# A change to a kernel

A Trainium2 kernel in raw Bass. Each change is traced through the code before it is run; then its result is given, and at the end why.

## The inputs

The reference program's inputs, by name, type and shape:

~~~text
L0_attn_representations: float32 [2, 1024, 128]
L0_attn_Wc: float32 [1280, 128]
L0_attn_bc: float32 [1280]
L0_attn_Wo: float32 [128, 1024]
L0_attn_bo: float32 [128]
L0_ffn_Wg: float32 [8, 128]
L0_ffn_W1: float32 [8, 256, 128]
L0_ffn_W2: float32 [8, 256, 128]
L0_ffn_W3: float32 [8, 128, 256]
L1_attn_a_params: float32 [64]
L1_attn_B_w: float32 [128, 128]
L1_attn_C_w: float32 [128, 128]
L1_attn_D: float32 [128]
L1_ffn_gate_w: float32 [8, 128]
L1_ffn_expert_bias: float32 [8]
L1_ffn_w1: float32 [8, 128, 352]
L1_ffn_w2: float32 [8, 352, 128]
L1_ffn_w3: float32 [8, 128, 352]
L2_attn_Wqkv: float32 [384, 128]
L2_attn_Wproj: float32 [128, 128]
L2_attn_bproj: float32 [128]
L2_ffn_tile_sigs: float32 [8, 32]
L2_ffn_W: float32 [8, 128, 128]
L2_ffn_b: float32 [8, 128]
L3_attn_weight_q: float32 [128, 128]
L3_attn_weight_k: float32 [128, 128]
L3_attn_weight_v: float32 [128, 128]
L3_attn_theta: float32 [128]
L3_ffn_Wg: float32 [128, 8]
L3_ffn_bg: float32 [8]
L3_ffn_W1: float32 [8, 128, 512]
L3_ffn_b1: float32 [8, 512]
L3_ffn_W2: float32 [8, 512, 128]
L3_ffn_b2: float32 [8, 128]
~~~

## The kernel

This version passes the check below. Parts that the changes do not touch are left out, as marked.

~~~python
from contextlib import ExitStack
import numpy as np
import concourse.bass as bass
from concourse import mybir
ALU = mybir.AluOpType
ACT = mybir.ActivationFunctionType
AX = mybir.AxisListType
F32 = mybir.dt.float32
BF16 = mybir.dt.bfloat16
U32 = mybir.dt.uint32
T = 2048
NT = T // 128
# ... lines 13 to 60 left out
ORDER_A = {
# ... lines 62 to 73 left out
    "vector": (
# ... lines 75 to 77 left out
        "gated.0 qk.2.0 qk.2.0 gated.0 qk.2.1 gated.0 rows.0 qk.2.1 max0 gated.0 rows.0 qk.2.1 rows.0 gated.0 rows.0 "
        "gated.0 gated.0 qk.3.0 rows.0 rows.0 gated.0 gated.0 rows.0 qk.3.0 rows.0 gated.0 gated.0 rows.0 rows.0 max0 "
        "qk.3.0 max0 rows.0 rows.0 max0 max0 gated.1 max0 gated.1 qk.3.1 rows.1 v.6 max0 max0 gated.1 gated.1 max0 "
        "v.2 max0 gated.1 rows.1 gated.1 rows.1 qk.3.1 max0 max0 rows.1 rows.1 max0 gated.1 v.2 max0 max0 qk.3.1 "
        "rows.1 gated.1 max0 max0 gated.1 gated.1 rows.1 gather.0 gather.0 gated.1 gated.1 rows.1 rows.1 rows.1 v.0 "
        "v.0 rows.1 rows.1 "),
    "scalar": (
# ... lines 85 to 92 left out
        "hout.1 xout.1 hout.1 silu.1 silu.1 hout.1 max0 v.0 hout.1 hout.1 v.0 gather.0 gather.0 "),
    "gpsimd": (
        "ln.0.0 ln.0.1 bias0 bias0 bias0 ln.0.3 ln.0.2 route.0 route.0 route.0 route.0 route.1 route.1 route.1 "
        "route.1 gather.0 gather.0 gather.0 gather.0 gather.0 gather.0 gather.0 gather.0 max0 "),
    "sync": (
        "qk.0.0 qk.0.1 qk.1.0 xrows.0 xrows.0 xrows.0 qk.1.1 xrows.0 xrows.0 xrows.0 max0 xrows.0 xrows.0 store.0 "
        "xrows.0 qk.2.0 xrows.0 store.0 xrows.0 xrows.0 store.0 store.0 store.0 xrows.1 xrows.1 store.0 xrows.1 "
        "store.0 store.0 xrows.1 store.0 xrows.1 store.0 store.0 store.0 qk.2.1 xrows.1 xrows.1 xrows.1 qk.3.0 "
        "store.1 xrows.1 xrows.1 xrows.1 store.1 store.1 store.1 store.1 store.1 xrows.1 store.1 store.1 max0 store.1 "
        "store.1 qk.3.1 store.1 store.1 "),
# ... lines 103 to 135 stand in the diff
}
ORDER_C = {
    "tensor": (
        "tail0 tables tables tables tables end0.2 xturn.2 xturn.2 tables up.2 xturn.2 up.2 tail0 tail0 tail0 tail0 "
        "ln.1.2 xturn.2 end0.3 up.2 up.2 down.2 up.2 up.2 ln.1.3 down.2 route.3 xturn.2 up.2 up.2 down.2 rec.0 up.2 "
# ... lines 141 to 162 left out
    "vector": (
        "tail0 tables tables end0.2 tables tables tail0 tail0 end0.2 ln.1.2 tables tail0 tables tail0 tables end0.3 "
        "tables end0.3 tables ln.1.3 gated.2 gated.2 tables gated.2 tables gated.2 tables gated.2 tables gated.2 "
# ... lines 166 to 168 left out
        "gated.3 gated.3 gated.3 gated.3 gather.2 end1.0 gated.3 ln.2.0 gated.3 gated.3 gated.3 rec.2 rec.2 gather.2 "
# ... lines 170 to 172 left out
        "tile.7 rec.3 rec.3 ffn2.0 ffn2.0 rec.3 ffn2.0 ffn2.0 tile.5 ffn2.0 ffn2.0 rec.3 tile.6 tile.6 gather.3 rec.3 "
        "ffn2.1 ffn2.1 end1.2 ffn2.1 ln.2.2 ffn2.1 end2.0 ffn2.1 tile.7 end2.0 ffn2.1 ln.3.0 ffn2.1 tile.7 tile.8 "
        "ffn2.1 tile.8 gather.3 l3start tile.9 end1.3 ffn2.2 ffn2.2 tile.9 ln.2.3 end2.1 ffn2.2 tile.10 ffn2.2 tile.8 "
# ... lines 176 to 178 left out
        "att3.0 tile.14 rows.4 end2.2 att3.0 ln.3.2 att3.0 tile.14 rows.4 att3.1 att3.0 tile.15 tile.15 rows.4 att3.1 "
        "rows.4 end2.3 end2.3 ln.3.3 att3.1 rows.4 route.5 att3.1 att3.1 route.5 rows.4 route.5 att3.1 att3.1 rows.4 "
        "att3.1 att3.1 rows.4 att3.1 att3.2 att3.2 att3.3 att3.3 att3.2 att3.2 rows.5 rows.5 end3.0 rows.5 att3.3 "
        "rows.5 rows.5 att3.2 rows.5 rows.5 rows.5 att3.2 att3.3 att3.3 att3.3 end3.1 att3.3 att3.3 att3.3 att3.3 "
        "end3.2 end3.3 tail0 tail0 "),
    "scalar": (
        "silu0 silu0 xout.2 xout.2 xout.2 ln.1.2 ln.1.2 silu.2 silu.2 silu.2 ln.1.3 silu.2 silu.2 xout.2 rows.2 "
        "silu.2 ln.1.3 rows.2 xout.2 silu.2 silu.2 route.3 rows.2 silu.2 rows.2 silu.2 xout.2 xout.2 silu.2 silu.2 "
        "xout.2 silu.2 rows.2 xout.2 route.3 route.3 silu.2 rows.2 silu.2 route.3 silu.2 silu.2 rows.2 xout.2 route.3 "
        "silu.2 rows.2 silu.2 xout.2 silu.2 xout.2 silu.2 rows.2 silu.2 silu.2 rows.2 silu.2 rows.2 xout.3 rows.2 "
        "silu.3 silu.3 xout.3 silu.3 xout.3 rows.3 silu.3 xout.3 silu.3 silu.3 rows.3 xout.3 silu.3 silu.3 gather.2 "
        "xout.3 silu.3 silu.3 xout.3 rows.3 rows.3 silu.3 silu.3 ln.2.0 gather.2 silu.3 silu.3 xout.3 ln.2.0 tile.0 "
        "rows.3 silu.3 rows.3 xout.3 xout.3 tile.1 silu.3 tile.0 silu.3 rows.3 tile.2 tile.1 ln.2.1 xout.3 rows.3 "
        "tile.2 ln.2.1 tile.3 silu.3 silu.3 silu.3 tile.4 tile.3 silu.3 rows.3 xout.3 tile.5 tile.0 silu.3 tile.4 "
        "silu.3 rows.3 silu.3 tile.1 tile.6 tile.5 rows.3 rows.3 tile.2 tile.7 tile.3 tile.6 tile.7 ffn2.0 tile.4 "
        "gather.3 ln.2.2 ln.2.2 tile.5 tile.8 tile.9 ffn2.1 gather.3 tile.8 tile.7 tile.6 tile.10 ln.3.0 tile.9 "
# ... lines 195 to 198 left out
        "hout.4 hout.4 att3.2 att3.3 xout.5 xout.5 hout.5 hout.5 xout.5 hout.5 att3.1 hout.5 hout.5 hout.5 gather.4 "
        "xout.5 xout.5 gather.4 hout.5 hout.5 xout.5 hout.5 hout.5 hout.5 hout.5 xout.5 xout.5 hout.5 hout.5 hout.5 "
        "hout.5 att3.2 gather.5 att3.3 gather.5 tail0 tail0 tail0 tail0 tail0 tail0 tail0 "),
    "gpsimd": (
        "clear2 ln.1.2 ln.1.3 route.3 route.3 route.3 route.3 gather.2 gather.2 gather.2 gather.2 gather.2 gather.2 gather.2 "
        "gather.2 ln.2.0 tile.0 tile.0 tile.0 tile.1 ln.2.1 tile.1 tile.1 tile.2 tile.2 tile.0 tile.2 tile.3 tile.3 "
        "tile.3 tile.4 tile.1 tile.4 tile.4 tile.2 tile.5 tile.3 tile.5 tile.5 tile.6 tile.6 tile.6 gather.3 gather.3 "
        "gather.3 tile.4 gather.3 tile.7 tile.5 gather.3 tile.7 tile.7 ln.2.2 gather.3 gather.3 gather.3 ln.3.0 "
# ... lines 207 to 209 left out
        "route.5 gather.4 gather.4 gather.4 gather.4 gather.4 gather.4 gather.4 gather.4 gather.5 gather.5 gather.5 "
        "gather.5 gather.5 gather.5 gather.5 gather.5 "),
# ... lines 212 to 224 left out
    def then_inc(self, *_):
        return self
class Engine:
    def __init__(self, e=None):
        self.e, self.past = e, {}
    def wait_ge(self, sem, value):
        if self.e is not None and self.past.get(id(sem), 0) < value:
            self.e.wait_ge(sem, value)
            self.past[id(sem)] = value
    def mm(self, o, l, r, start=True, stop=True):
        return self.e.matmul(o, l, r, start=start, stop=stop) if self.e else Nothing()
    def tr(self, o, i, idn):
        return self.e.transpose(o, i, idn) if self.e else Nothing()
# ... lines 238 to 261 left out
    def acp(self, o, a):
        return self.e.copy(o, a) if self.e else Nothing()
# ... lines 264 to 274 left out
    def scatter(self, rows, index, i):
        if not self.e:
            return Nothing()
        return self.e.indirect_dma_start(rows, bass.IndirectOffsetOnAxis(ap=index, axis=0), i, None)
    def gather(self, o, rows, index):
        if not self.e:
            return Nothing()
        return self.e.indirect_dma_start(o, None, rows, bass.IndirectOffsetOnAxis(ap=index, axis=0))
# ... lines 283 to 290 left out
class Marks:
    def __init__(self, sem):
        self.new, self.sems, self.place, self.bank, self.known = sem, {}, {}, {}, False
# ... lines 294 to 316 left out
    def take(self, ring):
        i = self.turn.get(ring, 0)
        self.turn[ring] = i + 1
        return ring[i % len(ring)]
    def vacant(self, b):
        return self.sem(f"bank{b}_empty"), self.n.get(f"bank{b}_full", 0)
    def filled(self, b, *keys):
        name = f"bank{b}_full"
        self.n[name] = self.n.get(name, 0) + 1
        self.named(name, self.n[name], keys)
        for k in keys:
            self.bank[k] = b
        return self.sem(name), 1
    def emptied(self, key, *keys):
        name, n = self.place[key]
        self.named(name.replace("full", "empty"), n, keys)
        return self.sem(name.replace("full", "empty")), 1
# ... lines 334 to 340 left out
    words, after = iter(side.split()), -1
# ... lines 342 to 370 left out
def _program(nc, A, out, ctx):
# ... lines 372 to 377 left out
    take, vacant, filled, emptied, bank = marks.take, marks.vacant, marks.filled, marks.emptied, marks.bank
    ps = ctx.enter_context(nc.psum_tensor("ps", [128, 8, CW], F32))
# ... lines 380 to 392 left out
    identb = cb[:, 0:128]
# ... lines 394 to 397 left out
    def v3(ap, k):
        return ap.rearrange("p (t k) -> p t k", k=k)
# ... lines 400 to 415 left out
    nsp = sm(96).bitcast(BF16)
# ... lines 417 to 430 left out
    on_sb = sb("on_sb", [128, 1024])
# ... lines 432 to 436 left out
    mT = sb("mT", [48, 2 * 128], BF16)
    wA = sb("wA", [128, 1280 + 1024])
# ... lines 439 to 470 left out
    w2l = on_sb[:, :]
# ... lines 472 to 482 left out
    bp2 = [wA[:, MISC_N + 128 + 64 * i:MISC_N + 192 + 64 * i].bitcast(BF16) for i in range(3)]
    btmp = wA[:, MISC_N:MISC_N + 128]
    MISC_E = MISC_COLS["b2"][0]
    def M(name):
        o_, n_ = MISC_COLS[name]
        return wA[:, o_:o_ + n_]
# ... lines 489 to 514 left out
    early = {"xin": [osb_[:, 256 * k:256 * k + 256] for k in range(3)],
             "hid": [on_sb[:, 512 * k:512 * k + 512] for k in range(2)],
# ... lines 517 to 521 left out
        ring = (early if J < FIRST[2] else late)["xin1" if name == "xin" and FIRST[2] <= J < FIRST[4] else name]
# ... lines 523 to 533 left out
    def cols(c):
        return slice(CW * c, CW * c + CW)
# ... lines 536 to 546 left out
        g, pr, hf, _ = SCHED[8 * u]
        return g, hf, pr, 1024 * (g // 4) + 512 * hf
    def searched(i):
        done = min(i + sum(j < i for j in EARLY), 16 * (NBL - 1))
        to = min(i + 1 + sum(j <= i for j in EARLY), 16 * (NBL - 1))
# ... lines 552 to 557 stand in the diff
        every = [(k, i) for k in range(COPIES[q]) for i in range(8)]
        n = 1 if q == 2 else 4
# ... lines 560 to 565 stand in the diff
            buf = lnbuf(layer, c)
            b = take(ring[0])
            pe.wait_ge(*vacant(b))
            pe.wait_ge(*at(ln_by(layer, c), layer, c, "normed"))
            if layer == 0 and c == 0:
                pe.wait_ge(*at("const_in", 1))
            for j in range(4):
                ins = pe.tr(ps[:, b, 128 * j:128 * j + 128], buf[:, 128 * j:128 * j + 128], ident)
            ins.then_inc(*filled(b, ("xnT", layer, c)))
        def split_transposes(n, c0, key):
            g24 = v3(gsp, 24)[:, c0 // 128:c0 // 128 + n, :]
            b = take(ring[0])
            pb = ps[:, b, :].bitcast(BF16)
            pe.wait_ge(*vacant(b))
            pe.wait_ge(*at("split_dve", *key))
            for j in range(n):
                ins = pe.tr(pb[0:24, 128 * j:128 * j + 128], g24[:, j, :], identb)
            ins.then_inc(*filled(b, ("splitT", *key)))
        def qk(c, ty):
            b = take(ring[0])
            pe.wait_ge(*vacant(b))
            pe.wait_ge(*at("xn", 0, c))
            pe.wait_ge(*at("wa0_in", 0))
            pe.mm(ps[:, b, :], wA[:, 128 * ty:128 * ty + 128], xnT[:, cols(c)]).then_inc(*filled(b, ("qk", c, ty)))
            yield
        def v(i):
            pe.wait_ge(*at("xn", 0, i // 4))
            for hf in range(2):
                b = take(ring[0])
                pe.wait_ge(*vacant(b))
                pe.wait_ge(*at("bias0_pool", "done"))
                pe.mm(ps[:, b, :], xnT[:, 128 * i:128 * i + 128], wA[:, 256 + 512 * hf:768 + 512 * hf], stop=False)
                pe.mm(ps[:, b, :], spread0[0:96, :], bvp[0:96, 512 * hf:512 * hf + 512], start=False).then_inc(
                    *filled(b, ("vps", i, hf)))
                yield
# ... lines 601 to 607 stand in the diff
                r = slice(64 * a, 64 * a + 64)
                b = banks[a] if len(banks) > 1 else banks[0] + a
                for n in range(2):
                    ins = pe.mm(ps[64 * n:64 * n + 64, b, :],
                                Qs[r, s, 2 * pr + a, 128 * qt + 64 * n:128 * qt + 64 * n + 64],
                                Ks[r, s, pr, 512 * hk:512 * hk + 512])
                if len(banks) > 1:
                    ins.then_inc(*filled(b, ("mx", B, m, a)))
            if len(banks) == 1:
                ins.then_inc(*filled(banks[0], ("mx", B, m)))
        def max_rows(B, b):
            k = B % 2
# ... lines 620 to 626 stand in the diff
                max_pair(0, m, (b0, take(ring[0])))
                yield
            max_rows(0, take(ring[0]))
        def pv(i):
            g, pr, hf, kt = SCHED[i]
            tile = 8 * (g // 4) + kt
            if kt == 0:
                pe.wait_ge(*vacant(6))
                pe.wait_ge(*vacant(7))
            pe.wait_ge(*at("exp", i))
            for n in range(2):
                r = slice(64 * n, 64 * n + 64)
                for a in range(2):
                    h = 4 * (g % 4) + 2 * pr + a
                    ins = pe.mm(ps[64 * a:64 * a + 64, 6 + n, :],
                                V0[r, 1024 * tile + 64 * h:1024 * tile + 64 * h + 64],
                                Ps[r, i % NP, 512 * a:512 * a + 512], start=kt == 0, stop=kt == 7)
                if kt == 7:
                    ins.then_inc(*filled(6 + n, ("pvd" if n else "pvd_low", i)))
            if kt < 7:
                ins.then_inc(*up(("pvd", i)))
        def unit_tail(u, k):
            if u < 0 or u >= 32:
                return
            g, hf, pr, c0 = unit(u)
# ... lines 652 to 657 stand in the diff
                                         psum_sb[:, 1024 * (u % 2):1024 * (u % 2) + 1024],
                                         Ps[:, (8 * u + 6) % NP, :], Ps[:, (8 * u + 7) % NP, :])):
                    for a in range(2):
                        r = 64 * (n % 2) + 32 * a
# ... lines 662 to 679 stand in the diff
                pe.wait_ge(*vacant(b))
            pe.wait_ge(*at("v", 15, 1))
# ... lines 682 to 687 stand in the diff
                    r = slice(64 * a, 64 * a + 64)
                    for n in range(2):
                        ins = pe.mm(ps[64 * n:64 * n + 64, b0 + a, :],
                                    Ks[r, s, pr, 128 * kt + 64 * n:128 * kt + 64 * n + 64],
                                    Qs[r, s, 2 * pr + a, 512 * hf:512 * hf + 512])
                ins.then_inc(*filled(b0, ("st", i)))
                pairs = searched(i)
                for p in pairs[:1]:
                    max_pair(*p, (take(ring[0]),))
# ... lines 697 to 699 left out
                for p in pairs[1:]:
                    max_pair(*p, (take(ring[0]),))
                if rows_of(i, AFTER[i >= 16]):
                    max_rows(rows_of(i, AFTER[i >= 16]), take(ring[0]))
# ... lines 704 to 713 left out
        def combine(layer, c, a):
            b = take(ring[0])
            pe.wait_ge(*vacant(b))
            pe.wait_ge(*at("gated", layer, c))
            for j in range(4):
                ins = pe.tr(ps[:, b, 128 * j:128 * j + 128], a[:, 128 * j:128 * j + 128], ident)
            ins.then_inc(*filled(b, ("delta", layer, c)))
        def end0(c):
            for _ in range(2 if under_attention(1, c) else 0):
                yield
            blend(0, c, acc_sb[:, cols(c)], *at("end0", c, "joined"))
        def blend(layer, c, a, *ready):
            b = take(ring[0])
            pe.wait_ge(*vacant(b))
            pe.wait_ge(*ready)
            for j in range(4):
                ins = pe.tr(ps[:, b, 128 * j:128 * j + 128], a[:, 128 * j:128 * j + 128], ident)
            ins.then_inc(*filled(b, ("delta", layer, c)))
        def end1(c):
            blend(1, c, bb_[c % 2], *at("s1", c))
        def end2(c):
            b = take(ring[0])
            pe.wait_ge(*vacant(b))
            pe.wait_ge(*at("tile", 4 * c + 3))
            pe.wait_ge(*at("tile", 4 * c + 2))
            pe.mm(ps[:, b, :], wA[:, 384:512], oT2[c % 2]).then_inc(*filled(b, ("proj2", c)))
            yield
            combine(2, c, acc_sb[:, 1024:1536])
        def tables():
            for k, (l, r) in enumerate(((M("bw"), C("ft")), (M("bw"), C("jft")), (C("fi"), M("cw")),
                                        (C("fij"), M("cw")))):
                b = take(ring[0])
                pe.wait_ge(*vacant(b))
                pe.wait_ge(*at("misc_in", 0))
                pe.wait_ge(*at("const2_in", 0))
                pe.mm(ps[:, b, 0:128], l, r).then_inc(*filled(b, ("mat", k)))
                yield
            b = take(ring[0])
            pe.wait_ge(*vacant(b))
            pe.mm(ps[:, b, 0:1], C("sm")[0:64, :], M("asc")[0:64, :]).then_inc(*filled(b, ("omega", 0)))
        def rec(c):
# ... lines 755 to 757 left out
            for k, w_ in enumerate((wt, wjt)):
                b = take(ring[0])
                pe.wait_ge(*vacant(b))
                pe.mm(ps[:, b, :], w_, x_).then_inc(*filled(b, ("bu", c, k)))
                yield
            b = take(ring[0])
            pe.wait_ge(*vacant(b))
            pe.wait_ge(*at("rec_dve", c, "states"))
            pe.mm(ps[:, b, :], gt_, bb_[c % 2], stop=False)
            pe.mm(ps[:, b, :], gjt, bj_[c % 2], start=False).then_inc(*filled(b, ("y1", c)))
        def position():
            b = take(ring[0])
            pe.wait_ge(*vacant(b))
            pe.wait_ge(*at("pos_dve", "signs"))
            pe.wait_ge(*at("late_in", 0))
            for j in range(8):
                ins = pe.mm(ps[:, b, 8 * j:8 * j + 8], pe_sb[:, 128 * j:128 * j + 128], b8[0:32, 0:8])
            ins.then_inc(*filled(b, ("pscore", 0)))
            yield
            split_transposes(8, 0, ("pos",))
        def ffn2(c):
            x_ = slice(CW * (c % 2), CW * (c % 2) + CW)
            pe.wait_ge(*at("xn", 2, c))
            pe.wait_ge(*at("gT", "pos"))
            for e8 in range(NE + 1):
                if e8 < NE:
                    b = take(ring[0])
                    pe.wait_ge(*vacant(b))
                    pe.mm(ps[:, b, :], cb_late[:, 128 * e8:128 + 128 * e8], gTT2[:, x_]).then_inc(
                        *filled(b, ("spread", c, e8)))
                    if e8:
                        yield
                if e8 == 1:
                    pe.wait_ge(*vacant(5))
                if e8 >= 1:
                    p = e8 - 1
                    pe.wait_ge(*at("xb", c, p))
                    pe.mm(ps[:, 5, :], w2l[:, 128 * p:128 * p + 128],
# ... lines 796 to 800 left out
            for i in range(3):
                ins = pe.mm(ps[:, 5, :], bp2[i], gTT2[:, x_], start=False, stop=i == 2)
            ins.then_inc(*filled(5, ("ffn", 2, c)))
        def tile(i):
            k = i % 2
            b = take(ring[0])
            pe.wait_ge(*vacant(b))
            pe.wait_ge(*at("xn", 2, i // 4))
            pe.mm(ps[:, b, 0:384], xnT[:, 128 * i:128 * i + 128], wA[:, 0:384]).then_inc(*filled(b, ("qkv", i)))
            yield
            b = take(ring[0])
            pe.wait_ge(*vacant(b))
            pe.wait_ge(*at(f"tile{k}_pool", i, "out"))
            pe.tr(ps[:, b, 0:128], ot2[k], ident).then_inc(*filled(b, ("tileT", i)))
        def att3(c):
# ... lines 816 to 819 left out
            for k, w_ in enumerate(("wq", "wk")):
                b = take(ring[0])
                pe.wait_ge(*vacant(b))
                pe.mm(ps[:, b, :], M(w_), xnT[:, cols(c)]).then_inc(*filled(b, ("qk3", c, k)))
                yield
            b = take(ring[0])
            pe.wait_ge(*vacant(b))
            for j in range(4):
                i0 = CW * c + 128 * j
                ins = pe.mm(ps[:, b, 128 * j:128 * j + 128], xnT[:, i0:i0 + 128], M("wv"))
            ins.then_inc(*filled(b, ("v3", c)))
            yield
            for jb in range(nb + 1):
                if jb < nb:
                    i0 = max(0, 128 * jb - o_)
                    b = take(ring[0])
                    pe.wait_ge(*vacant(b))
                    pe.wait_ge(*at("qk3_sb", c, 1))
                    pe.mm(ps[:, b, i0:512], kT3[:, 128 * jb:128 * jb + 128], qT3[:, o_ + i0:o_ + 512]).then_inc(
                        *filled(b, ("sc3", c, jb)))
                    yield
                if jb == 1:
                    pe.wait_ge(*vacant(5))
                    pe.wait_ge(*at("v3_sb", c))
                if jb >= 1:
# ... lines 845 to 847 left out
                    pe.mm(ps[:, 5, i0:512], v3_[:, 128 * pj:128 * pj + 128], scb[pj % 4][:, i0:512], start=pj == 0,
                          stop=pj == nb - 1).then_inc(
                        *(filled(5, ("pv3", c, pj)) if pj == nb - 1 else up(("pv3", c, pj))))
# ... lines 851 to 853 left out
        def route(q):
            layer, h = GROUPS[q]
            n = 8 * COPIES[q]
            b = take(ring[0])
            pe.wait_ge(*vacant(b))
# ... lines 859 to 861 left out
            for j in range(8):
                i0 = 1024 * h + 128 * j
                ins = pe.mm(ps[:, b, 8 * j:8 * j + 8], xnT[:, i0:i0 + 128],
                            (wg0, M("wg1"), None, M("wg3"))[layer])
            ins.then_inc(*filled(b, ("gscore", q)))
# ... lines 867 to 869 left out
            pe.wait_ge(*vacant(b))
            pe.wait_ge(*(at("route_dve", q, "chosen") if q != 2 else at("route_pool", q, "chosen")))
            pe.mm(ps[:, b, 0:8 * n], below, ohs[:, 0:8 * n])
            pe.mm(ps[:, b, 128:128 + 8 * n], onesb, ohs[:, 0:8 * n]).then_inc(*filled(b, ("ranks", q)))
        number = {}
        def x_turned(q):
            for J in range(FIRST[q], FIRST[q + 1]):
                b = take(ring[0])
                pe.wait_ge(*vacant(b))
# ... lines 879 to 882 left out
                ins.then_inc(*filled(b, ("xT", J)))
                yield
        def up_ffn(q):
            layer = GROUPS[q][0]
            for J in range(FIRST[q], FIRST[q + 1]):
                for k in range(2):
                    b = 2 * k if layer == 1 else 2 * (J % 2)
                    if layer == 1 or k == 0:
                        pe.wait_ge(*vacant(b))
# ... lines 892 to 898 left out
                    if layer == 1:
                        for f, w_ in enumerate(up_weights(1, buf("up", J)[:, UP1 * k:UP1 * k + UP1])):
                            ins = pe.mm(ps[:, b + f // 3, 128 * (f % 3):128 * (f % 3) + 128], w_, x_)
                        ins.then_inc(*filled(b, ("hidden_ps", J, k)))
                    elif layer == 3:
                        for f, w_ in enumerate(up_weights(3, buf("bias", J)[:, FETCHED * k:FETCHED * k + FETCHED])):
                            ins = pe.mm(ps[:, b + k, 128 * f:128 * f + 128], w_, x_)
                        ins.then_inc(*(filled(b, ("hidden_ps", J, 1)) if k else up(("hidden_ps", J, 0))))
                    else:
                        ins = pe.mm(ps[:, b + k, :], x_, up_weights(layer, number[J][k])[0])
                        if k:
                            ins.then_inc(*filled(b, ("hidden_ps", J, 1)))
                    yield
        def h_turned(q):
# ... lines 913 to 916 left out
            for J in range(FIRST[q], FIRST[q + 1]):
                h_ = buf("hid", J)
                for k in range(2):
                    if layer or k == 0:
                        b = take(ring[0])
                        pe.wait_ge(*vacant(b))
                    pe.wait_ge(*at("hid", J, k if layer == 1 else 1))
                    o = 0 if layer else 256 * k
                    for f in range(chunks):
                        i0 = wide * k + 128 * f
                        ins = pe.tr(ps[:, b, o + 128 * f:o + 128 * f + 128], h_[:, i0:i0 + 128], ident)
                    if layer or k:
                        ins.then_inc(*filled(b, ("hT", J, k)))
                        yield
        def down_ffn(q):
            layer = GROUPS[q][0]
            wide, chunks = HIDDEN[layer], HIDDEN[layer] // 128
            for J in range(FIRST[q], FIRST[q + 1]):
                b = take(ring[0])
                pe.wait_ge(*vacant(b))
# ... lines 937 to 940 left out
                for k in range(2):
                    for f in range(chunks):
                        i0 = wide * k + 128 * f
                        ins = pe.mm(ps[:, b, 128 * k:128 * k + 128], h_[:, i0:i0 + 128],
                                    down_weights(layer, number[J][k], f), start=f == 0, stop=f == chunks - 1)
                ins.then_inc(*filled(b, ("yrow", J)))
                yield
        stages = {"xturn": x_turned, "up": up_ffn, "hturn": h_turned, "down": down_ffn, "ln": ln, "qk": qk, "v": v, "max0": max0, "tail0": tail0,
                  "end0": end0, "end1": end1, "end2": end2, "tables": tables, "rec": rec, "position": position,
# ... lines 950 to 952 left out
        ring[0] = (4, 6, 7)
        follow(ORDER_C["tensor"], stages)
    def vector_program(dve):
        def ln(layer, c):
            x4, xc = xtiles(c), v3(lnbuf(layer, c), 128)
# ... lines 958 to 981 left out
        def split(src, n, c0, key):
            tmp = v3(g3, 8)[:, c0 // 128:c0 // 128 + n, :]
            g24 = v3(gsp, 24)[:, c0 // 128:c0 // 128 + n, :]
# ... lines 985 to 993 left out
        def split_out(n, c0, dst, key):
            dve.wait_ge(*at("splitT", *key))
            dve.wait_ge(*at("clear_g", 0))
            pb = ps[:, bank["splitT", *key], :].bitcast(BF16)
            dve.cp(dst[0:24, c0:c0 + 128 * n], pb[0:24, 0:128 * n]).then_inc(*emptied(("splitT", *key), ("gT", *key)))
# ... lines 999 to 1045 left out
        def unit_tail(u, k):
            if u < 0 or u >= 32:
                return
            g, hf, pr, c0 = unit(u)
            m = u % 2
            if k == 1:
                half = osb_[:, 512 * m:512 * m + 512]
                dve.wait_ge(*at("osb_low", u))
                dve.wait_ge(*at("pvd", 8 * u + 7))
                dve.tt(half, half, ps[:, bank["pvd", 8 * u + 7], :], ALU.add).then_inc(
                    *emptied(("pvd", 8 * u + 7), ("osb", u)))
            if k == 5:
                dve.wait_ge(*at("lcol_in", u))
                if u >= 1:
                    dve.wait_ge(*at("lscr_in", u - 1))
                dve.red(lsum, lcol[:, :].rearrange("p (a q) -> p q a", a=2), ALU.add).then_inc(*up(("lsum", u)))
                dve.wait_ge(*at("lsum", u))
                dve.rec(lsum, lsum).then_inc(*up(("lcol_dve", u)))
            if k == 10:
                dve.wait_ge(*at(f"recip_in{m}", u))
                dve.wait_ge(*at("osb", u))
                if u >= 2:
# ... lines 1068 to 1074 stand in the diff
                if u >= 1:
                    dve.wait_ge(*at("acc", u - 1))
                src = ps[:, bank["proj", u], :]
                if pi == 0:
                    dve.wait_ge(*at("wb0_in", 0))
                    ins = dve.ts(dst, src, bo[:, 0:1], None, ALU.add)
                else:
                    ins = dve.tt(dst, dst, src, ALU.add)
                ins.then_inc(*emptied(("proj", u), ("acc", u)))
# ... lines 1084 to 1089 stand in the diff
                    dve.wait_ge(*at("yrow", FIRST[2] - 1))
                dve.memset(Qs[:, s, :, :], 0.0).then_inc(*up(("clear_q", s)))
            for i in range(256):
                pairs = searched(i)
                for p in pairs[:1]:
# ... lines 1095 to 1114 left out
        def combine(layer, c):
            dve.wait_ge(*at("delta", layer, c))
            dve.tt(xtiles(c), xtiles(c), v3(ps[:, bank["delta", layer, c], :], 128), ALU.add).then_inc(
                *emptied(("delta", layer, c), ("x", layer + 1, c)))
        def end0(c):
# ... lines 1120 to 1125 left out
            else:
                dve.wait_ge(*at(t, c, "leaky"))
                dve.tt(a, a, xnT[:, cols(c)], ALU.add).then_inc(*up((t,), ("end0", c, "joined")))
            yield
            blend(0, c)
        def blend(layer, c):
# ... lines 1132 to 1136 left out
            dve.tt(xtiles(c), xtiles(c), v3(t, 128), ALU.add).then_inc(*emptied(("delta", layer, c), ("x", layer + 1, c)))
# ... lines 1138 to 1148 left out
        def tables():
            t = "tables_dve"
            for k, dst in enumerate((wt, wjt, gt_, gjt)):
# ... lines 1152 to 1154 left out
                dve.cp(dst, ps[:, bank["mat", k], 0:128]).then_inc(*emptied(("mat", k), ("mat_sb", k)))
# ... lines 1156 to 1222 left out
        def bias2():
            dst, t = bp2, "bias2"
            b_ = M("b2")
            dve.wait_ge(*at("late_in", 0))
            dve.cp(dst[0], b_).then_inc(*up((t,)))
            dve.wait_ge(*last(t))
            dve.tt(btmp, b_, dst[0], ALU.subtract).then_inc(*up((t,)))
            dve.wait_ge(*last(t))
            dve.cp(dst[1], btmp).then_inc(*up((t,)))
            dve.wait_ge(*last(t))
            dve.tt(btmp, btmp, dst[1], ALU.subtract).then_inc(*up((t,)))
            dve.wait_ge(*last(t))
            dve.cp(dst[2], btmp).then_inc(*up((t, 0)))
            dve.wait_ge(*last(t))
            yield
        def position():
# ... lines 1239 to 1246 left out
            s, g, q = v3(gs[:, 0:64], 8), v3(oh2[:, 0:64], 8), v3(oh1[:, 0:64], 8)
            dve.wait_ge(*at("pscore", 0))
            dve.cp(s, v3(ps[:, bank["pscore", 0], 0:64], 8)).then_inc(*emptied(("pscore", 0), ("pscore_sb", 0)))
# ... lines 1250 to 1307 left out
        def att3(c):
# ... lines 1309 to 1311 left out
            for k, dst in enumerate((qT3, kT3)):
# ... lines 1313 to 1319 left out
                dve.ts(dst[:, o_:o_ + 512], ps[:, bank["qk3", c, k], :], ex, None, ALU.mult).then_inc(
# ... lines 1321 to 1440 left out
        def route_beside(q):
            layer, h = GROUPS[q]
            s, a, g = (v3(x[:, 64 * h:64 * h + 64], 8) for x in (gs, g1, g3))
# ... lines 1444 to 1446 left out
            dve.cp(s, v3(ps[:, bank["gscore", q], 0:64], 8)).then_inc(*emptied(("gscore", q), ("gscore_sb", q)))
# ... lines 1448 to 1472 left out
        def gated(q):
# ... lines 1474 to 1478 left out
            for J in range(FIRST[q], FIRST[q + 1]):
                for k in range(0 if layer == 1 else 1, 2):
# ... lines 1481 to 1485 left out
                    if layer == 0:
                        dve.tt(v3(buf("hid", J)[:, 0:512], 256), v3(buf("sil", J), 256), ps[:, b:b + 2, 256:512],
# ... lines 1488 to 1492 left out
        def rows(q):
# ... lines 1494 to 1496 left out
            for J in range(FIRST[q], FIRST[q + 1]):
# ... lines 1498 to 1503 left out
                else:
                    dve.wait_ge(*at(f"bias_in{J % 3}", J))
                    ins = dve.tt(v3(buf("yrow", J), 128), v3(src, 128), v3(buf("bias", J), FETCHED)[:, :, 4:132], ALU.add)
                ins.then_inc(*emptied(("yrow", J), ("yrow_sb", J)))
                yield
        def gather(q):
# ... lines 1510 to 1533 left out
        stages = {"gated": gated, "rows": rows, "ln": ln, "qk": qk, "v": v, "max0": max0, "tail0": tail0,
                  "end0": end0, "end1": end1, "end2": end2, "tables": tables, "rec": rec, "position": position,
                  "ffn2": ffn2, "tile": tile, "att3": att3, "end3": end3, "route": route, "bias2": bias2, "l3start": l3start,
                  "gather": gather}
# ... lines 1538 to 1541 left out
    def scalar_program(act):
        def ln(layer, c):
# ... lines 1544 to 1546 left out
            elif layer:
                x4, xc = xtiles(c), v3(lnbuf(layer, c), 128)
# ... lines 1549 to 1559 left out
            act.acp(xnT[:, cols(c)], ps[:, bank["xnT", layer, c], :]).then_inc(
                *emptied(("xnT", layer, c), ("xn", layer, c)))
        def qk(c, ty):
# ... lines 1563 to 1574 left out
            for k in range(3):
# ... lines 1576 to 1578 left out
                act.acp(pt[k], f0 if k == 0 else f1).then_inc(*up(("qk_act", c, ty, k)))
# ... lines 1580 to 1587 left out
                       scale=0.01).then_inc(*up(("v_small", i, hf)))
        def max_rows(B):
            k = B % 2
            act.wait_ge(*at("rowsT", B))
# ... lines 1592 to 1599 stand in the diff
        def ffn_out(layer, c):
            act.wait_ge(*at("ffn", layer, c))
            act.af(gT[:, cols(c)], ps[:, bank["ffn", layer, c], :], ACT.Silu).then_inc(
                *emptied(("ffn", layer, c), ("ffn_act", layer, c)))
        def unit_tail(u, k):
            if u < 0 or u >= 32:
                return
            m = u % 2
            if k == 1:
                act.wait_ge(*at("pvd_low", 8 * u + 7))
                if u >= 2:
                    act.wait_ge(*at("scaled", u - 2))
                act.acp(osb_[:, 512 * m:512 * m + 512], ps[:, bank["pvd_low", 8 * u + 7], :]).then_inc(
                    *emptied(("pvd_low", 8 * u + 7), ("osb_low", u)))
                act.wait_ge(*at("sum", u))
                if u >= 1:
                    act.wait_ge(*at("lcol_in", u - 1))
                act.acp(lrow[:, :], ps[:, bank["sum", u], :]).then_inc(*emptied(("sum", u), ("lrow", u)))
# ... lines 1618 to 1623 stand in the diff
                act.wait_ge(*at("st", i))
                if i == 0:
                    for k4 in range(4):
                        act.wait_ge(*at(f"scr_out{k4}", 2 + k4 // 2, k4 % 2))
                if i >= NP:
# ... lines 1629 to 1632 left out
                act.af(Ps[:, i % NP, :], ps[:, b0:b0 + 2, :].rearrange("p a t -> p (a t)"), ACT.Exp,
# ... lines 1634 to 1643 left out
        def tile(i):
# ... lines 1645 to 1649 left out
            act.acp(qkv[k][:, 128:384], ps[:, bank["qkv", i], 128:384]).then_inc(*up(("qkv_sb", i)))
# ... lines 1651 to 1657 left out
            act.acp(oT2[c % 2][:, 128 * (i % 4):128 * (i % 4) + 128], ps[:, bank["tileT", i], 0:128]).then_inc(
# ... lines 1659 to 1663 left out
        def att3(c):
            o_ = 512 * (c % 2)
            act.wait_ge(*at("v3", c))
# ... lines 1667 to 1669 left out
            act.acp(v3_[:, o_:o_ + 512], ps[:, bank["v3", c], :]).then_inc(*emptied(("v3", c), ("v3_sb", c)))
# ... lines 1671 to 1674 left out
            act.acp(s3b[c % 2], ps[:, 5, :]).then_inc(*emptied(("pv3", c, nb - 1), ("s3", c)))
# ... lines 1676 to 1708 left out
        def x_out(q):
            for J in range(FIRST[q], FIRST[q + 1]):
# ... lines 1711 to 1713 left out
                act.acp(buf("xT", J), ps[:, bank["xT", J], 0:TILE]).then_inc(*emptied(("xT", J), ("xT_sb", J)))
                yield
        def silu(q):
            layer = GROUPS[q][0]
            for J in range(FIRST[q], FIRST[q + 1]):
                for k in range(0 if layer else 1, 2):
# ... lines 1720 to 1723 left out
                    if layer == 0:
                        if J >= 2:
                            act.wait_ge(*at("hid", J - 2, 1))
                        act.af(v3(buf("sil", J), 256), ps[:, b:b + 2, 0:256], ACT.Silu).then_inc(*up(("silu", J, k)))
# ... lines 1728 to 1731 left out
        def h_out(q):
# ... lines 1733 to 1735 left out
            for J in range(FIRST[q], FIRST[q + 1]):
                for k in range(0 if layer else 1, 2):
# ... lines 1738 to 1741 left out
                    if layer == 0:
                        ins = act.acp(h_, ps[:, b, :])
# ... lines 1744 to 1765 left out
        def rows(q):
            if GROUPS[q][0] != 1:
                return
            for J in range(FIRST[q], FIRST[q + 1]):
# ... lines 1770 to 1772 left out
                act.acp(buf("yrow", J), ps[:, bank["yrow", J], 0:TILE]).then_inc(
                    *emptied(("yrow", J), ("yrow_sb", J)))
                yield
        def gather(q):
# ... lines 1777 to 1805 left out
    def pool_program(pool):
# ... lines 1807 to 1825 left out
        def max_rows(B):
# ... lines 1827 to 1831 left out
            if B >= 2:
                pool.wait_ge(*at("rowsT", B - 2))
# ... lines 1834 to 1890 left out
        def end0(c):
# ... lines 1892 to 1896 left out
            pool.tt(a, a, xnT[:, cols(c)], ALU.add).then_inc(*up(("end0_pool",), ("end0", c, "joined")))
        def tile(i):
# ... lines 1899 to 1926 left out
            pool.tt(v3(ot2[k], 8), v3(ot2[k], 8), bc8(ls), ALU.mult).then_inc(*up((t, i, "out")))
# ... lines 1928 to 1987 left out
        def gather(q):
# ... lines 1989 to 1992 left out
            for k in range(2):
# ... lines 1994 to 2000 left out
                for i in range(4 * k, 4 * k + 4):
                    rows = gT[:, 128 * (8 * h + i):128 * (8 * h + i) + 128]
                    if layer < 3:
                        pool.gather(rows, ysort[h], slots[q][:, i:i + 1]).then_inc(*landed((f"rows_in{i}",)))
                        rows = (y2b[k][:, 128 * (i % 4):128 * (i % 4) + 128] if layer else
                                acc_sb[:, 1024 * h + 128 * i:1024 * h + 128 * i + 128])
                    pool.gather(rows, ysort[h], slots[q][:, (8 if layer < 3 else 0) + i:(9 if layer < 3 else 1) + i]
# ... lines 2008 to 2014 left out
        follow(ORDER_A["gpsimd"], {"ln": ln, "max0": max0, "bias0": bias0, "route": route, "gather": gather})
        beside(attention(), SIDE_B["gpsimd"], {"end0": end0, "ln": ln, "route": route, "gather": gather})
        follow(ORDER_C["gpsimd"], {"clear2": clear2, "ln": ln, "tile": tile, "route": route, "gather": gather})
    def sync_program(sp):
# ... lines 2019 to 2028 left out
        def stack(g, heads):
# ... lines 2030 to 2038 left out
            for h in heads:
                hh = 4 * q + h
                r0 = 64 * (h % 2)
                t = slice(1024 * b, 1024 * b + 1024)
# ... lines 2043 to 2045 left out
        def rows_in(B):
            s, k = (B // 2) % 3, B % 2
            sp.wait_ge(*at("rows", B))
            for a in range(2):
                sp.dma(Qs[64 * a + 48:64 * a + 51, s, 2 * (B % 2) + a, :],
                       mT[24 * a:24 * a + 24, 128 * k:128 * k + 128]).then_inc(*landed((f"rows{a}_in", B)))
# ... lines 2052 to 2070 left out
        def feed0():
# ... lines 2072 to 2077 left out
            sp.dma(wA[:, 0:1280], A["L0_WcT"]).then_inc(*landed(("wa0_in", 0)))
# ... lines 2079 to 2084 left out
            sp.dma(wA[:, 1280:2304], A["L0_WoT"]).then_inc(*landed(("wb0_in", 0)))
            sp.dma(w_up0, A["L0_up"]).then_inc(*landed(("w0_in",)))
            sp.dma(w_down0, A["L0_down"]).then_inc(*landed(("w0_in", 0)))
        def unit_tail(u, k):
            if u < 0 or u >= 32:
                return
            if k == 1:
                sp.wait_ge(*at("lrow", u))
                if u >= 1:
                    sp.wait_ge(*at("lsum", u - 1))
                sp.dma(lcol[:, 0:8], lrow[0:64:32, :]).then_inc(*landed(("lcol_in",)))
                sp.dma(lcol[:, 8:16], lrow[64:128:32, :]).then_inc(*landed(("lcol_in", u)))
            if k != 6:
                return
            m = u % 2
            rec = rec_sb[:, 512 * m:512 * m + 512]
            sp.wait_ge(*at("lcol_dve", u))
            if u >= 2:
                sp.wait_ge(*at(f"recip_in{m}", u - 2))
                sp.wait_ge(*at("scaled", u - 2))
            else:
                for J in (FIRST[2] - 2, FIRST[2] - 1):
                    sp.wait_ge(*at(f"ysort_out{J % 2}", J))
            sp.dma(lscr[m], lsum).then_inc(*landed(("lscr_in", u)))
            sp.wait_ge(*at("lscr_in", u))
            for a in range(2):
                sp.dma(rec[64 * a:64 * a + 64, :], lscr[m, a].partition_broadcast(64)).then_inc(
                    *landed((f"recip_in{m}", u) if a else (f"recip_in{m}",)))
# ... lines 2113 to 2118 stand in the diff
            stack(2, range(4))
            sp.wait_ge(*at("v", 15, 1))
            sp.dma(wA[:, 0:MISC_E], A["misc"][:, 0:MISC_E]).then_inc(*landed(("misc_in", 0)))
            for i, (g, _, _, _) in enumerate(SCHED):
                loc = i % 32
# ... lines 2124 to 2145 left out
        def tail0():
            for lo, hi in ((260, 262), (262, 263), (263, 264), (264, 268), (268, 270), (270, 271), (271, 272)):
                for x in range(lo, hi):
                    tails(x)
                if hi == 272:
# ... lines 2151 to 2154 left out
                    sp.dma(wA[:, MISC_E:MISC_N], A["misc"][:, MISC_E:MISC_N]).then_inc(*landed(("late_in",)))
# ... lines 2156 to 2185 left out
        def load_rows(J, q):
# ... lines 2187 to 2189 left out
            sp.dma(v3(buf("xin", J), 128), xsort[GROUPS[q][1]][r:r + TILE, :].rearrange("(k p) d -> p k d", p=128)
# ... lines 2191 to 2201 left out
        def store(q):
            for J in range(FIRST[q], FIRST[q + 1]):
# ... lines 2204 to 2208 left out
                sp.dma(ysort[GROUPS[q][1]][r:r + TILE, :].rearrange("(k p) d -> p k d", p=128), v3(buf("yrow", J), 128)
# ... lines 2210 to 2245 left out
def constants():
# ... lines 2247 to 2253 left out
    w = 2 * np.pi * n * k / 128
# ... lines 2255 to 2268 left out
    s = -2 * np.sin(2 * np.pi * j * k / 128)
# ... lines 2270 to 2348 left out
~~~

## The check

Each version is built for the chip and then run in the instruction-level simulator with its race detector on. The run must end, and the outputs must be finite and agree with the reference within bounds. A version can fail by a data race, a semaphore race, a deadlock, NaN or inf, wrong values, a read of memory that it has not written, or a refusal by the build. The simulator fills memory that was never written with NaN and refuses most reads of bytes that still belong to an earlier tile.

## Change 1, to the kernel above

~~~diff
--- before.py
+++ after.py
@@ -103,33 +103,33 @@
 }
 SIDE_B = {
     "tensor": (
-        "30 end0.1 35 end0.0 58 ln.1.1 60 ln.1.0 96 end0.0 138 end0.0 140 ln.1.0 end0.0 142 end0.1 149 ln.1.0 156 "
-        "end0.1 161 ln.1.1 169 ln.1.1 175 route.2 179 route.2 route.2 184 route.2 186 route.2 187 end0.1 189 route.2 "
-        "190 route.2 192 route.2 196 route.2 route.2 198 route.2 199 route.2 route.2 202 route.2 204 route.2 route.2 "
-        "207 route.2 216 route.2 route.2 217 route.2 219 route.2 220 route.2 224 route.2 225 ln.1.0 route.2 route.2 "
-        "230 route.2 231 route.2 237 route.2 238 route.2 239 route.2 242 route.2 248 route.2 route.2 route.2 253 "
+        "30 end0.1 35 end0.0 58 ln.1.1 60 ln.1.0 96 end0.0 144 end0.0 146 ln.1.0 end0.0 148 end0.1 154 ln.1.0 161 "
+        "end0.1 166 ln.1.1 173 ln.1.1 179 route.2 183 route.2 route.2 188 route.2 189 route.2 190 end0.1 192 route.2 "
+        "193 route.2 195 route.2 199 route.2 route.2 201 route.2 202 route.2 route.2 205 route.2 207 route.2 route.2 "
+        "209 route.2 218 route.2 route.2 219 route.2 221 route.2 222 route.2 226 route.2 227 ln.1.0 route.2 route.2 "
+        "231 route.2 232 route.2 238 route.2 239 route.2 240 route.2 243 route.2 248 route.2 route.2 route.2 253 "
         "route.2 ln.1.1 "),
     "vector": (
         "-1 gather.1 29 gather.1 34 gather.1 gather.1 40 gather.1 64 gather.1 72 gather.1 104 gather.1 111 gather.1 "
-        "127 gather.1 133 end0.0 137 end0.0 138 end0.0 139 gather.1 140 ln.1.0 144 end0.1 154 end0.1 156 end0.1 158 "
-        "ln.1.1 165 ln.1.0 166 end0.0 175 route.2 176 route.2 route.2 177 route.2 route.2 182 route.2 183 ln.1.0 184 "
-        "route.2 189 route.2 190 route.2 194 route.2 199 route.2 route.2 202 route.2 route.2 ln.1.1 204 end0.1 "
-        "route.2 207 route.2 ln.1.1 208 route.2 route.2 210 route.2 214 ln.1.1 216 route.2 217 route.2 route.2 "
-        "route.2 route.2 218 route.2 221 route.2 225 route.2 227 route.2 route.2 230 route.2 238 route.2 242 route.2 "
+        "133 gather.1 139 end0.0 143 end0.0 144 end0.0 145 gather.1 146 ln.1.0 149 end0.1 159 end0.1 161 end0.1 163 "
+        "ln.1.1 169 ln.1.0 170 end0.0 179 route.2 180 route.2 route.2 181 route.2 route.2 186 route.2 187 ln.1.0 188 "
+        "route.2 192 route.2 193 route.2 197 route.2 202 route.2 route.2 205 route.2 route.2 ln.1.1 207 end0.1 "
+        "route.2 209 route.2 ln.1.1 210 route.2 route.2 212 route.2 216 ln.1.1 218 route.2 219 route.2 route.2 "
+        "route.2 route.2 220 route.2 223 route.2 227 route.2 228 route.2 route.2 231 route.2 239 route.2 243 route.2 "
         "route.2 ln.1.0 247 route.2 255 route.2 "),
     "scalar": (
-        "56 ln.1.1 115 ln.1.0 131 ln.1.1 136 route.2 140 route.2 141 ln.1.0 149 ln.1.0 169 ln.1.1 173 route.2 176 "
-        "route.2 177 route.2 183 route.2 187 route.2 route.2 189 route.2 195 route.2 201 route.2 202 route.2 route.2 "
-        "route.2 203 route.2 204 route.2 205 route.2 route.2 211 route.2 route.2 213 route.2 215 ln.1.0 219 route.2 "
-        "220 route.2 223 route.2 route.2 224 route.2 228 route.2 230 route.2 234 route.2 239 route.2 240 route.2 244 "
+        "56 ln.1.1 115 ln.1.0 137 ln.1.1 142 route.2 146 route.2 147 ln.1.0 154 ln.1.0 173 ln.1.1 177 route.2 180 "
+        "route.2 181 route.2 187 route.2 190 route.2 route.2 192 route.2 198 route.2 204 route.2 205 route.2 route.2 "
+        "route.2 206 route.2 207 route.2 207 route.2 route.2 213 route.2 route.2 215 route.2 217 ln.1.0 221 route.2 "
+        "222 route.2 225 route.2 route.2 226 route.2 229 route.2 231 route.2 235 route.2 240 route.2 241 route.2 245 "
         "route.2 246 route.2 255 route.2 256 ln.1.1 route.2 "),
     "gpsimd": (
         "1 gather.1 10 gather.1 12 gather.1 22 gather.1 32 gather.1 45 gather.1 74 gather.1 81 gather.1 120 gather.1 "
-        "121 end0.0 131 end0.0 141 ln.1.0 end0.1 end0.0 143 ln.1.0 route.2 147 gather.1 148 end0.1 149 route.2 156 "
-        "ln.1.1 159 ln.1.1 172 route.2 174 route.2 177 route.2 end0.1 179 route.2 182 gather.1 route.2 187 route.2 "
-        "191 route.2 192 end0.1 route.2 196 route.2 197 route.2 199 route.2 200 route.2 ln.1.1 route.2 206 route.2 "
-        "207 route.2 211 route.2 213 route.2 route.2 route.2 ln.1.0 220 route.2 ln.1.0 221 route.2 222 route.2 223 "
-        "route.2 224 route.2 227 ln.1.1 229 route.2 234 route.2 236 route.2 239 route.2 240 route.2 243 route.2 246 "
+        "121 end0.0 137 end0.0 147 ln.1.0 end0.1 end0.0 149 ln.1.0 route.2 152 gather.1 153 end0.1 154 route.2 161 "
+        "ln.1.1 164 ln.1.1 176 route.2 178 route.2 181 route.2 end0.1 183 route.2 186 gather.1 route.2 190 route.2 "
+        "194 route.2 195 end0.1 route.2 199 route.2 200 route.2 202 route.2 203 route.2 ln.1.1 route.2 208 route.2 "
+        "209 route.2 213 route.2 215 route.2 route.2 route.2 ln.1.0 222 route.2 ln.1.0 223 route.2 224 route.2 225 "
+        "route.2 226 route.2 228 ln.1.1 230 route.2 235 route.2 237 route.2 240 route.2 241 route.2 244 route.2 246 "
         "route.2 248 route.2 256 end0.0 route.2 "),
     "sync": (
         ""),
@@ -552,6 +552,8 @@
         return [(1 + t // 16, t % 16) for t in range(done, to)]
     def rows_of(i, step):
         return i // 16 + 1 if i % 16 == MS[i >= 16] + step and i // 16 + 1 < NBL else None
+    def proj_step(u):
+        return 17 if u < 30 else 12
     def choice_steps(q):
         return (2, 2, 14, 3, 1, 2)[q]
     def scatters(q):
@@ -560,6 +562,7 @@
         return [every[i:i + n] for i in range(0, len(every), n)]
     def tensor_program(pe):
         ring = [(4, 5, 6, 7)]
+        beside_sums = {}
         def ln(layer, c):
             for _ in range(2 if under_attention(layer, c) else 0):
                 yield
@@ -601,7 +604,7 @@
         def max_pair(B, m, banks):
             g, pr = B // 2, B % 2
             s, qt, hk = g % 3, m // 2, m % 2
-            for b in banks:
+            for b in banks if len(banks) > 1 else (banks[0], banks[0] + 1):
                 pe.wait_ge(*vacant(b))
             pe.wait_ge(*at(f"stack{s}_in", g))
             for a in range(2):
@@ -620,7 +623,14 @@
             pb = ps[:, b, :].bitcast(BF16)
             pe.wait_ge(*vacant(b))
             pe.wait_ge(*at("rows_split", B))
-            pe.tr(pb[0:48, 0:128], nsp[:, 48 * k:48 * k + 48], identb).then_inc(*filled(b, ("rowsT", B)))
+            if B == 0:
+                pe.tr(pb[0:48, 0:128], nsp[:, 0:48], identb).then_inc(*filled(b, ("rowsT", B)))
+                return
+            pe.wait_ge(*vacant(b + 1))
+            for n in range(2):
+                r = slice(64 * n, 64 * n + 64)
+                ins = pe.tr(ps[:, b + n, :].bitcast(BF16)[0:48, 0:64], nsp[r, 48 * k:48 * k + 48], identb[r, r])
+            ins.then_inc(*filled(b, ("rowsT", B)))
         def max0():
             for m in range(16):
                 b0 = take(ring[0])
@@ -652,6 +662,8 @@
             if k == 1:
                 b = take(ring[0])
                 pe.wait_ge(*vacant(b))
+                pe.wait_ge(*vacant(b + 1))
+                beside_sums[u] = b + 1
                 pe.wait_ge(*at("exp", 8 * u + 7))
                 pe.wait_ge(*(at("sums", u, 4) if u < BY_DVE else at("sums_dve", u)))
                 for n, src in enumerate((Ps[:, (8 * u + 5) % NP, :],
@@ -662,18 +674,21 @@
                         ins = pe.mm(ps[r:r + 32, b, :], onesf[:, 0:32], src[:, 512 * a:512 * a + 512],
                                     start=n < 2, stop=n > 1)
                 ins.then_inc(*filled(b, ("sum", u)))
-            if k == 12:
+            if k == proj_step(u):
                 pi = 2 * (g % 4) + pr
-                b = take(ring[0])
+                b = beside_sums[u + 2] if u < 30 else take(ring[0])
                 pe.wait_ge(*vacant(b))
                 pe.wait_ge(*at("scaled", u))
                 if u == 0:
                     pe.wait_ge(*at("wb0_in", 0))
-                pe.mm(ps[:, b, :], wA[:, 1280 + 128 * pi:1408 + 128 * pi],
-                      on_sb[:, 512 * (u % 2):512 * (u % 2) + 512]).then_inc(*filled(b, ("proj", u)))
+                for r in range(0, 128, 32):
+                    ins = pe.mm(ps[r:r + 32, b, :], wA[:, 1280 + 128 * pi + r:1312 + 128 * pi + r],
+                                on_sb[:, 512 * (u % 2):512 * (u % 2) + 512])
+                ins.then_inc(*filled(b, ("proj", u)))
         def tails(x):
             unit_tail(x // 8 - 1, x % 8)
             unit_tail(x // 8 - 2, x % 8 + 8)
+            unit_tail(x // 8 - 3, x % 8 + 16)
         def attention():
             ring[0] = (0, 2, 4)
             for b in range(8):
@@ -682,6 +697,7 @@
             for i, (g, pr, hf, kt) in enumerate(SCHED):
                 s, b0 = g % 3, take(ring[0])
                 pe.wait_ge(*vacant(b0))
+                pe.wait_ge(*vacant(b0 + 1))
                 pe.wait_ge(*at("rows0_in", 2 * g + pr))
                 pe.wait_ge(*at("rows1_in", 2 * g + pr))
                 for a in range(2):
@@ -1068,7 +1084,7 @@
                     dve.wait_ge(*at("proj", u - 2))
                 half = slice(512 * m, 512 * m + 512)
                 dve.tt(on_sb[:, half], osb_[:, half], rec_sb[:, half], ALU.mult).then_inc(*up(("scaled", u)))
-            if k == 12:
+            if k == (18 if u < 30 else 12):
                 pi = 2 * (g % 4) + pr
                 dst = acc_sb[:, c0:c0 + CW]
                 dve.wait_ge(*at("proj", u))
@@ -1084,6 +1100,7 @@
         def tails(x):
             unit_tail(x // 8 - 1, x % 8)
             unit_tail(x // 8 - 2, x % 8 + 8)
+            unit_tail(x // 8 - 3, x % 8 + 16)
         def attention():
             for s in (1, 2):
                 if s == 1:
@@ -1592,8 +1609,12 @@
             if B >= 2:
                 act.wait_ge(*at("rows0_in", B - 2))
                 act.wait_ge(*at("rows1_in", B - 2))
-            pb = ps[:, bank["rowsT", B], :].bitcast(BF16)
-            act.acp(mT[:, 128 * k:128 * k + 128], pb[0:48, 0:128]).then_inc(*emptied(("rowsT", B), ("rows", B)))
+            b, dst = bank["rowsT", B], mT[:, 128 * k:128 * k + 128]
+            if B == 0:
+                ins = act.acp(dst, ps[:, b, :].bitcast(BF16)[0:48, 0:128])
+            else:
+                ins = act.acp(v3(dst, 64), ps[0:48, b:b + 2, :].bitcast(BF16)[:, :, 0:64])
+            ins.then_inc(*emptied(("rowsT", B), ("rows", B)))
         def max0():
             max_rows(0)
             yield
@@ -1618,6 +1639,7 @@
         def tails(x):
             unit_tail(x // 8 - 1, x % 8)
             unit_tail(x // 8 - 2, x % 8 + 8)
+            unit_tail(x // 8 - 3, x % 8 + 16)
         def attention():
             for i in range(256):
                 b0 = bank["st", i]
@@ -2113,6 +2135,7 @@
         def tails(x):
             unit_tail(x // 8 - 1, x % 8)
             unit_tail(x // 8 - 2, x % 8 + 8)
+            unit_tail(x // 8 - 3, x % 8 + 16)
         def attention():
             sp.wait_ge(*at("yrow", FIRST[2] - 1))
             stack(1, range(4))
~~~

### Trace

1. Hunks in order.
 - `SIDE_B`: side work under attention moves to later steps on tensor, vector, scalar and gpsimd.
 - `proj_step(u)`: 17 for u < 30, else 12. `beside_sums` maps a unit to a bank.
 - `max_pair`: a single-bank call also waits for bank b+1.
 - `max_rows`, B > 0: two 64-row transposes into banks b and b+1, read by one scalar copy.
 - `unit_tail` k=1: also waits for b+1 and records it.
 - Projection: goes into `beside_sums[u + 2]`, in four 32-column matmuls.
 - `tails`: a third call with k = x%8+16, on four engines.
 - Scores: also wait for b0+1.
 - Vector: acc moves to k=18 for u < 30.

2. Is `beside_sums[u + 2]` set before use? `unit_tail(x // 8 - 1, x % 8)` runs first. At x=25 it runs unit 2, k=1, and the third call then runs unit 0, k=17. At x=161 it is units 19 and 17. At x=257 it is 31 and 29. Units 30 and 31 stay at x=260 and 268 through the second call. Negative units return. The key always exists.

3. Are the four projection matmuls legal and complete? The outputs are `ps[r:r + 32, b, :]` for r=0,32,64,96. The weights are columns 1280+128pi+r to 1312+128pi+r, with K=128 and N=512, one bank. The default start=True clears bits only in the quadrant written, as the Trainium skill's PSUM page says, so no strip disturbs another. Only the last matmul increments, and matmuls complete in program order. This closes.

4. Is `on_sb` overwritten before the delayed projection reads it? `scaled(u)` at k=10 has `dve.wait_ge(*at("proj", u - 2))`. scaled(2) runs at x=34 and proj(0) at x=25; scaled(30) runs at 258 and proj(28) at 249. That wait closes it. acc(29) at 258 also precedes acc(30) at 260.

5. Split transposes: `nsp[r, 48 * k:48 * k + 48]` is [64,48] and `identb[r, r]` is a diagonal block, giving [48,64]. The two row tiles write different banks, so the row-tile collision rule is kept. Columns are unit step, 64 in number, starting on a word. The copy reads [48,2,64] into `v3(dst, 64)`, also [48,2,64]. The pair is released through bank b, and every printed attention user of b+1 waits for b as well, the projection through the sum that is issued just before it in the same `tails` call. This closes. B=0 keeps the old single-bank form, needed by ring (4,5,6,7).

6. Can proj(29) still be under read when `up_ffn` writes bank 1 or 3, waiting only for the even bank? In ORDER_C, tensor does tail0 (proj 30), then four `tables` steps, before up.2. On ring (4,6,7) mat 2 returns to proj(30)'s bank. `vacant` there waits for acc(30), which itself waits on `at("acc", u - 1)`. So the read of proj(29) is complete. Bank 5 users wait on `vacant(5)`. Closed.

7. Does the moved side work match the accumulator? acc(14) moves from x=132 to 138, and vector end0.0 from 133 to 139. acc(15) moves from 140 to 146, and vector end0.1 from 144 to 149. Both agree.

8. What does the new release of the odd bank do to progress? proj(u) is issued by tensor at x=8(u+3)+1. Its bank is emptied by vector at k=18, x=8(u+3)+2, one step later. The ring has three entries, `ring[0] = (0, 2, 4)`. Take an ordinary step with i%8=1 and name the entries P, Q, R. Scores of i take P, the search takes Q, the sum takes R, and proj fills R+1. At i+1 scores take P and the search takes Q. At i+2 scores take R and wait for R+1. Vector needs only the search of i+1 to reach its tails(i+1), so this order progresses, with no take to spare.

9. Is there a step with one more take after the sum? The new tensor list has "161 end0.1", and 161 = 8*20+1. The tensor `end0(1)` yields twice (words 30 and 148), so the third word, 161, runs `blend`, with `b = take(ring[0])`. The vector list agrees: its third end0.1 word, where the delta is consumed, is also 161, before ln.1.1 at 163. Formerly both stood at 156, which is no sum step.

10. Tracing step 161 on tensor:
 - Scores 161 take P.
 - The search takes Q.
 - The sum of unit 19 takes R, and proj(17) fills R+1.
 - The blend of end0.1 takes P.
 - Scores 162 take Q.
 - The search of step 162, `max_pair(*p, (take(ring[0]),))`, takes R.

 The new line `for b in banks if len(banks) > 1 else (banks[0], banks[0] + 1)` makes that search wait for R+1, so for acc(17).

11. Can vector deliver acc(17)? It belongs to tails(162), since 162//8-3=17 and 162%8+16=18. The vector loop begins step 162 with `pairs = searched(i)` and `for p in pairs[:1]`, the search of that step, which needs tensor's search result. Step 162 has a pair unless the cap 16*(NBL-1) is reached; with sixteen blocks the cap is 240. Vector's tails call is in left-out lines; the printed loop puts the first pair at the head of the step. Tensor then waits for acc(17), vector waits for the search of step 162, and acc(17) stands behind that wait in vector's in-order queue.

12. Could another take shift the rotation to safety? An additional search or row transpose at 161 would hand R to scores 162. Those also gained `pe.wait_ge(*vacant(b0 + 1))` and precede the search, so the cycle stays. The words 193, 201 and 209 of route.2 are on sum steps too, and repeat the pattern if they take a bank. Before the change the sum's bank was freed by scalar's copy, with no dependence on the search, and the odd bank carried no separate count.

13. Weighing: operands, bank ownership and buffer reuse close. The fault found is the cycle at steps 161 and 162 between tensor's wait for the odd bank and vector's search wait. It is fixed by queue order, so it holds on every schedule, provided vector's tails follow its first search as the printed head of the loop suggests. The forecast is a deadlock; the remaining doubt is in the left-out placement of the tails calls.

Verdict before the run: it deadlocks (chance of passing: 37 in 100).

### Result

The version deadlocked.

~~~text
DeadlockException: Deadlock detected!
simulate(): machine quiescent with 16 timeline(s) still parked — deadlock:
  Core 0: DVE waits for PE, PE waits for DVE.
  Core 0: DVE is stuck at I-10525 (TensorReduce, kernel.py:249): bank0_full (Sem110) is 134 and must be >= 135. PE I-4543 (Matmult, kernel.py:235) would add 1, but comes 3 instructions after I-4540, where PE is stuck; 92 more instructions would add to it.
  Core 0: PE is stuck at I-4540 (Matmult, kernel.py:235): bank1_empty (Sem113) is 7 and must be >= 8. DVE I-10531 (TensorScalarPtr, kernel.py:243) would add 1, but comes 4 instructions after I-10525, where DVE is stuck; 5 more instructions would add to it.
  Core 0: PL is stuck at I-15152 (TensorScalarPtr, kern
~~~

## Trying a fix

Steps 9 to 11 found it: PE I-4540 is likely search 162, waiting for `bank1_empty` 8 from `dve.ts`, likely acc(17); DVE's reduce awaits `bank0_full` 135, from I-4543. Both third end0.1 words must leave sum step 161; the 193, 201 and 209 words likely take no bank.

~~~diff
--- before.py
+++ after.py
@@ -104,5 +104,5 @@
 SIDE_B = {
     "tensor": (
-        "30 end0.1 35 end0.0 58 ln.1.1 60 ln.1.0 96 end0.0 144 end0.0 146 ln.1.0 end0.0 148 end0.1 154 ln.1.0 161 "
+        "30 end0.1 35 end0.0 58 ln.1.1 60 ln.1.0 96 end0.0 144 end0.0 146 ln.1.0 end0.0 148 end0.1 154 ln.1.0 162 "
         "end0.1 166 ln.1.1 173 ln.1.1 179 route.2 183 route.2 route.2 188 route.2 189 route.2 190 end0.1 192 route.2 "
         "193 route.2 195 route.2 199 route.2 route.2 201 route.2 202 route.2 route.2 205 route.2 207 route.2 route.2 "
@@ -112,5 +112,5 @@
     "vector": (
         "-1 gather.1 29 gather.1 34 gather.1 gather.1 40 gather.1 64 gather.1 72 gather.1 104 gather.1 111 gather.1 "
-        "133 gather.1 139 end0.0 143 end0.0 144 end0.0 145 gather.1 146 ln.1.0 149 end0.1 159 end0.1 161 end0.1 163 "
+        "133 gather.1 139 end0.0 143 end0.0 144 end0.0 145 gather.1 146 ln.1.0 149 end0.1 159 end0.1 162 end0.1 163 "
         "ln.1.1 169 ln.1.0 170 end0.0 179 route.2 180 route.2 route.2 181 route.2 route.2 186 route.2 187 ln.1.0 188 "
         "route.2 192 route.2 193 route.2 197 route.2 202 route.2 route.2 205 route.2 route.2 ln.1.1 207 end0.1 "
~~~

With the blend after step 162, scores 162 take P and search 162 takes Q, so vector can reach acc(17). The blend then takes R and waits only for the even bank. Vector empties it at 162, before scores 164 want R and before ln.1.1 at 163. The risk is a later extra take on a sum step, from the left-out EARLY table or route lines, or a race that the deadlock hid. A pass is more likely than not. Chance of passing: 80 in 100.

The patched version passed the check.

The run confirms that moving both third end0.1 words to 162 ends the deadlock and that the rest passes in the simulator; the patched version was not run on a chip. The patch cures the cycle, adds no wait and gives up only the blend's place at 161. That 193, 201 and 209 take no bank, and that unit 17 was meant, were guesses at left-out lines, which a pass alone does not prove. That both words must leave 161 is more than was shown: only the tensor word takes a bank and turns the ring, and the vector word was not tried at 161 alone.

## Why change 1 failed

Queue order in the code decides the case: a wait for a bank's release cannot be met when the releasing instruction stands, in its own engine's queue, behind a result that the waiting engine has yet to issue.

Before the change the sum's bank was freed by the scalar copy, and after the waits for all eight banks at the head of `attention()` no printed take from the ring waited for b+1. On a chip the same semaphore waits would never be met, so it would hang (not run).

The trace in hindsight. The cause was reached; steps 9 to 11 decided it, and the patched version bears them out.

One count falls short, in step 6: "then four `tables` steps, before up.2". ORDER_C prints five, the fifth after `end0.2` and two `xturn.2`; the conclusion does not rest on it.

Step 11 rested on the unseen place of vector's tails, which the message settles by putting the release behind the stuck reduction. Step 11's sixteen blocks remain a guess. Step 12's remark on 193, 201 and 209 stays conditional; the patched version leaves those words in place and passes.

To carry over. When an entry of a rotating ring gains a second bank that is released later, recount the takes between its fill and its release, those of side work included. Then check that the instruction that frees that bank is not queued behind a wait for something that the waiting engine issues only after its own wait.
